# A change to a kernel

A Trainium2 kernel in raw Bass. Each change is traced through the code before it is run; then its result is given, and at the end why.

## The inputs

From the reference program:

~~~python
kernel_name = 'mk_recurrent_d2_jaxref_r8_9f4800'
~~~

The reference program's inputs, by name, type and shape:

~~~text
L0_attn_in_features: float32 [4, 1024, 128]
L0_attn_W_q: float32 [128, 128]
L0_attn_W_k: float32 [128, 128]
L0_attn_W_v: float32 [128, 128]
L0_attn_W_o: float32 [128, 128]
L0_ffn_W1: float32 [512, 128]
L0_ffn_b1: float32 [512]
L0_ffn_W2: float32 [128, 512]
L0_ffn_b2: float32 [128]
L0_ffn_scale: float32 []
L1_attn_Wq: float32 [128, 128]
L1_attn_Wk: float32 [128, 128]
L1_attn_Wv: float32 [128, 128]
L1_attn_Wg: float32 [128, 128]
L1_ffn_router_w: float32 [8, 128]
L1_ffn_router_b: float32 [8]
L1_ffn_fc1_w: float32 [8, 512, 128]
L1_ffn_fc1_b: float32 [8, 512]
L1_ffn_fc2_w: float32 [8, 128, 512]
L1_ffn_fc2_b: float32 [8, 128]
L1_ffn_layer_scale: float32 [8, 128]
~~~

## The kernel

This version passes the check below. Parts that the changes do not touch are left out, as marked.

~~~python
from contextlib import ExitStack
import numpy as np
import concourse.bass as bass
from concourse import mybir
F32 = mybir.dt.float32
BF16 = mybir.dt.bfloat16
I32 = mybir.dt.int32
ALU = mybir.AluOpType
ACT = mybir.ActivationFunctionType
AX = mybir.AxisListType
P = 128
B, S, D = 4, 1024, 128
H, DH = 16, 8
NT = S // P
NTILES = B * NT
HALF = 512
FF = 512
FC = FF // P
# ... lines 19 to 24 stand in the diff
K_ROWS = {"hi": (0, 3, 5), "mid": (1, 4), "lo": (2,)}
Q_PARTS, K_PARTS = {"hi": 0, "mid": 1, "lo": 2}, {"hi": 2, "mid": 1, "lo": 0}
PAIRED = ((0, slice(0, 3 * DH), slice(0, 3 * DH)), (3 * DH, slice(0, 2 * DH), slice(DH, 3 * DH)),
          (5 * DH, slice(0, DH), slice(2 * DH, 3 * DH)))
NE = 8
N = B * S
# ... lines 31 to 36 left out
BUFS = 3
# ... lines 38 to 56 left out
    def sb(self, name, shape, dt=F32):
        return self.stack.enter_context(self.nc.sbuf_tensor(name, shape, dt))
    def psum(self, name):
        return self.stack.enter_context(self.nc.psum_tensor(name, [P, 8, HALF], F32))
    def sem(self, name):
        return self.stack.enter_context(self.nc.semaphore(name))
def slot_width(slot):
    c, jt = slot
# ... lines 65 to 80 left out
class Groups:
    def __init__(self, m):
        self.q, self.k = m.sb("q_groups", [P, QUADS, 2, S], BF16), m.sb("k_groups", [P, QUADS, 2, S], BF16)
        self.zeroed = m.sem("groups_zeroed")
        self.loaded = [m.sem(f"groups_loaded{s}") for s in range(QUADS)]
# ... lines 86 to 120 left out
    def load_first(self, sp, A, b, s):
        for half in range(2):
            r = slice(ROWS * half, ROWS * half + ROWS0)
            for dst, src in ((self.q, A["q0"]), (self.k, A["k0"])):
                sp.dma_start(dst[r, s], src[b, :, 4 * s + half:4 * s + half + 3:2]).then_inc(self.loaded[s], 16)
    def load_second(self, sp, A, b, s):
        for half in range(2):
            for at, q_rows, k_rows in PAIRED:
                for dst, src, rows in ((self.q, A["q1"], q_rows), (self.k, A["k1"], k_rows)):
                    r = slice(ROWS * half + at, ROWS * half + at + rows.stop - rows.start)
                    sp.dma_start(dst[r, s], src[b, 4 * s + half:4 * s + half + 3:2, rows].rearrange("a r s -> r a s")
                                 ).then_inc(self.loaded[s], 16)
class SecondLayer:
    def __init__(self, m, kept_until):
        self.w_out, self.w_proj, self.w_vg = m.sb("w_outC", [P, D]), m.sb("w_projC", [P, 4, P]), m.sb("w_vgC", [P, 2, P])
        self.w_router, self.b_router = m.sb("w_routerC", [P, NE]), m.sb("b_routerC", [P, NE])
        self.ident, self.same_head = m.sb("identC", [P, P]), m.sb("same_headC", [P, P])
        self.tables = m.sb("tablesC", [P, 4, S])
        self.eps, self.power, self.warm = m.sb("epsC", [P, NT]), m.sb("powC", [P, NT]), m.sb("warmC", [P, NT])
# ... lines 140 to 146 left out
        self.x1, self.xn = m.sb("x1C", [P, NT, D]), m.sb("xnC", [P, NT, D])
# ... lines 148 to 150 left out
    def consts(self):
        return [(self.w_out, "w_outT"), (self.w_proj, "w_proj1"), (self.w_router, "w_routerT"), (self.w_vg, "w_vg1"),
                (self.tables, "tables1"), (self.same_head, "same_head")]
    def load_u(self, sp, A, b):
        sp.dma_start(self.u[:, :, :], A["u"][b + 1].rearrange("(t p) c -> p t c", p=P)).then_inc(self.sems["in_loaded"], 16)
    def load_x(self, sp, A, b):
        sp.dma_start(self.x[:, :, :], A["x"][b].rearrange("(t p) c -> p t c", p=P)).then_inc(self.sems["in_loaded"], 16)
# ... lines 158 to 161 left out
def store_heads(sp, A, x, c, held, stored):
    b, s = divmod(x, QUADS)
    for hq in range(4):
        sp.dma_start(A["o0"][b, 4 * s + hq, :, c * HALF:(c + 1) * HALF], held[VW * hq:VW * hq + 2 * DH, :]).then_inc(stored[c], 16)
class LastParts:
# ... lines 167 to 170 left out
        self.ready, self.stored = m.sem("last_lo_ready"), m.sem("last_parts_stored")
# ... lines 172 to 179 left out
    def store(self, sp, A, name, part):
        for layer, parts in (("q1", Q_PARTS), ("k1", K_PARTS)):
            r, j = DH * parts[name], 0 if layer == "q1" else 1
            sp.dma_start(A[layer][B - 1, :, r:r + DH, :], part[:, j, :]).then_inc(self.stored, 16)
# ... lines 184 to 211 left out
class TokenOrder:
    def __init__(self, m):
        self.causal, self.before, self.rank = m.sb("causalD", [P, P]), m.sb("beforeR", [P, P], BF16), m.sb("rankR", [P, NE])
        self.loaded = m.sem("constR")
    def load(self, sp, A):
        for dst, src in ((self.causal, A["causal"]), (self.before, A["before"]), (self.rank, A["rank"].broadcast_to((P, NE)))):
            sp.dma_start(dst[:, :], src).then_inc(self.loaded, 16)
class ExpertBuffers:
    def __init__(self, m):
        self.ident = m.sb("identE", [P, P])
# ... lines 222 to 225 left out
    def load_ident(self, sp, A):
        sp.dma_start(self.ident[:, :], A["ident"]).then_inc(self.x_in[0], 16)
# ... lines 228 to 242 left out
def split_rows(dst, it, part):
    return one(dst, it)[:, :, DH * part:DH * part + DH, :].rearrange("a h d s -> (a h) d s")
def project_and_ffn(nc, A, groups, kept_until):
    LOW, HIGH = slice(0, P // 2), slice(P // 2, P)
    with Space(nc) as m:
        ps = m.psum("psA")
        ident = m.sb("identA", [P, P])
        cos, sin = m.sb("cosA", [P, S]), m.sb("sinA", [P, S])
        w_proj = m.sb("w_projA", [P, 3, P])
# ... lines 252 to 259 stand in the diff
        xn, xnT = m.sb("xnA", [P, NT, D]), m.sb("xnTA", [P, 2, S])
        terms = m.sb("termsA", [P, 2, 4, HALF])
        roped, rest = m.sb("ropedA", [P, 2, S]), m.sb("restA", [P, 2, S])
        odd = m.sb("oddA", [P, 8])
        w1e, w2e = m.sb("w1eA", [P, FF]), m.sb("w2eA", [P, FC, P])
# ... lines 265 to 278 stand in the diff
        h_done, gelu_done, u_done, u_ready = (m.sem(n) for n in ("h_doneA", "gelu_doneA", "u_doneA", "u_readyA"))
# ... lines 280 to 286 stand in the diff
        with nc.Block() as block:
            @block.sync
            def _(sp):
                def load(b):
                    sp.dma_start(x[:, :, :], A["x"][b].rearrange("(t p) c -> p t c", p=P)).then_inc(x_loaded, 16)
                def store_parts(b, name, part):
                    for j, (layer, rows) in enumerate((("q0", Q_ROWS), ("k0", K_ROWS))):
                        for r in rows[name]:
                            sp.dma_start(A[layer][b, DH * r:DH * r + DH].rearrange("r h s -> (r h) s"),
# ... lines 296 to 301 left out
                for dst, src in consts:
                    sp.dma_start(dst[:], src).then_inc(loaded, 16)
                sp.dma_start(b2[:, :], A["b2"].broadcast_to((P, D))).then_inc(loaded, 16)
                sp.dma_start(scale[:, :], A["scale"].broadcast_to((P, 1))).then_inc(loaded, 16)
                groups.load_masks(sp, A)
                sp.wait_ge(ready, 4)
                for i, n in enumerate(("q0", "k0")):
                    for b in range(B):
                        sp.dma_start(A[n][b, AUG:ROWS0].rearrange("r h s -> (r h) s"), aug[:, i, :]).then_inc(aug_stored, 16)
                sp.wait_ge(xn_ready, NT)
                load(1)
                for b in range(B):
                    if b + 2 < B:
                        sp.wait_ge(xn_ready, NT * (b + 2))
# ... lines 316 to 325 left out
                    sp.dma_start(A["v0"][b], vaug[:, b % 2].rearrange("p t h d -> p (t h d)")).then_inc(stored[b % 2], 16)
# ... lines 327 to 334 left out
                for s in range(GROUPS_AHEAD):
                    sp.wait_ge(groups.loaded[s], 64)
            @block.vector
            def _(dve):
# ... lines 339 to 347 left out
                def rope(b, half):
                    dve.wait_ge(roped_ready, 2 * b + half + 1)
                    dve.wait_ge(projected, 2 * b + half + 1)
                    for j in range(2):
                        V.tensor_tensor(terms[:, half, 2 * j, :], ps[:, 4 + j, :], cos[:, halves[half]], ALU.mult)
                        for source, target in ((LOW, HIGH), (HIGH, LOW)):
                            ins = V.tensor_tensor(terms[target, half, 2 * j + 1, :], ps[source, 4 + j, :], sin[source, halves[half]],
                                                  ALU.mult)
                    ins.then_inc(terms_ready, 1)
# ... lines 357 to 372 stand in the diff
                    if half == 0 and b >= 2:
                        dve.wait_ge(stored[b % 2], 16 * STORES * (b // 2))
                    dve.wait_ge(u_done, 2 * b + half + 1)
                    V.tensor_tensor(u[:, b % 2, fours[half], :], ps[:, 6 + half, :].rearrange("p (t c) -> p t c", c=D),
                                    b2[:, None, :].broadcast_to((P, 4, D)), ALU.add).then_inc(u_ready, 1)
                V.memset(eps[:, :], LN_EPS).then_inc(ready, 1)
# ... lines 379 to 383 left out
                groups.clear(V, groups.k)
                dve.wait_ge(loaded, 16 * (len(consts) + 2))
# ... lines 386 to 394 stand in the diff
                        add_bias(b - 1, 1)
                        weights(b)
                    rope(b, 1)
                def read_early(first, last):
                    for n in range(first, last):
# ... lines 400 to 406 left out
            def _(pool):
                pool.sem_inc(roped_ready, 2)
                def deviation(b):
                    pool.wait_ge(moments, NT * (b + 1))
                    nc.gpsimd.tensor_scalar(shift[:, :], mom[:, :, 0], -1.0, None, ALU.mult).then_inc(shift_ready, 1)
                    nc.gpsimd.tensor_tensor(var[:, :], mom[:, :, 1], eps[:, :], ALU.add).then_inc(var_ready, 1)
# ... lines 413 to 417 left out
                def rope(b, half):
                    pool.wait_ge(terms_ready, 2 * b + half + 1)
                    for j in range(2):
                        ins = nc.gpsimd.tensor_tensor(roped[:, j, halves[half]], terms[:, half, 2 * j, :],
                                                      terms[:, half, 2 * j + 1, :], ALU.add)
                    ins.then_inc(roped_ready, 1)
# ... lines 424 to 437 left out
                nc.gpsimd.memset(vaug[:, :, :, :, :], 1.0).then_inc(ready, 1)
                for b in range(B):
# ... lines 440 to 443 left out
                    rope(b, 1)
# ... lines 445 to 448 left out
            def _(act):
                def normalise(b):
                    act.wait_ge(shift_ready, 2 * b + 2)
# ... lines 452 to 457 stand in the diff
                        nc.scalar.copy(xnT[:, b % 2, halves[half]], ps[:, 4 + half, :]).then_inc(xnT_ready, 1)
                def keep_v(b):
                    if b >= 2:
                        act.wait_ge(stored[b % 2], 16 * STORES * (b // 2))
                    for half in range(2):
                        act.wait_ge(v_done, 2 * b + half + 1)
                        nc.scalar.copy(vaug[:, b % 2, fours[half], :, 0:DH].rearrange("p t h d -> p (t h) d"),
                                       ps[:, 6 + half, :].rearrange("p (g d) -> p g d", d=DH)).then_inc(v_kept, 1)
# ... lines 466 to 471 left out
                def gelu(b, half):
                    for c in range(FC):
                        act.wait_ge(h_done, 2 * FC * b + FC * half + c + 1)
# ... lines 475 to 494 stand in the diff
                        if b >= 1:
                            act.wait_ge(stored[(b + 1) % 2], 16 * STORES * ((b + 1) // 2))
                        first_part(b + 1, 0)
            @block.tensor
            def _(pe):
                def turn_rows(b):
                    for t in range(NT):
                        pe.wait_ge(xn_ready, NT * b + t + 1)
# ... lines 503 to 513 stand in the diff
                    ins.then_inc(projected, 1)
                def values(b):
                    for t in range(NT):
                        ins = nc.tensor.matmul(ps[:, 6 + t // 4, (t % 4) * P:(t % 4) * P + P], xnT[:, b % 2, t * P:t * P + P],
                                               w_proj[:, 2, :], start=True, stop=True)
                        if t % 4 == 3:
                            ins.then_inc(v_done, 1)
                def two_maxima(n):
                    if n == 0:
                        pe.wait_ge(groups.masks_loaded, 48)
                        pe.wait_ge(groups.loaded[0], 64)
                    if n == 2:
                        pe.wait_ge(terms_ready, 2 * B)
# ... lines 527 to 529 left out
                def feed_forward(b, half):
                    first = 2 * FC * b + FC * half
                    for c in range(FC):
                        if b == B - 1 and half == 1:
                            two_maxima(8 + 2 * c)
                        if first + c >= 2:
# ... lines 536 to 541 stand in the diff
                            two_maxima(16 * half + 2 * t)
                        for c in range(FC):
                            if t == 0:
                                pe.wait_ge(gelu_done, first + c + 1)
                            ins = nc.tensor.matmul(ps[:, 6 + half, t * P:t * P + P], hT[:, c, t * P:t * P + P],
                                                   w2e[:, c, :], start=(c == 0), stop=(c == FC - 1))
# ... lines 548 to 566 stand in the diff
                    if b + 1 < B:
                        pe.wait_ge(terms_ready, 2 * b + 3)
                        project(b + 1, 1)
                        pe.wait_ge(u_ready, 2 * b + 2)
                        values(b + 1)
def attention(nc, A, groups, second, kept_until):
# ... lines 573 to 580 left out
    AHEAD, DELAY = 16, 4
    RING, BANKS = 4, 3
    LAG, DEEP = 5, 16
    def stream(x):
        first = [(x + 2, g) for g in range(AHEAD)]
        after = [(x + 1, g) for g in range(AHEAD, UNITS)] + first[:DELAY] + [(x + 1, None)] + first[DELAY:]
# ... lines 587 to 601 left out
    with Space(nc) as m:
        ps = m.psum("psB")
        mxb = [ps[:, i, :] for i in range(RING)]
        st = [ps[:, i, :] for i in (4, 5, 6, 2, 3)]
        pv = ps[:, 7, :]
        ident, g2 = second.ident, second.sems
        choose, hide, hide_later = groups.masks
        q, k, in_loaded = groups.q, groups.k, groups.loaded
        mx, mx2 = groups.mx, groups.mx2
        neg = m.sb("negB", [64, 2, P], BF16)
# ... lines 612 to 618 stand in the diff
        out_kept, out_stored = m.sem("out_keptB"), kept_until.heads_stored
        max_done, max_read, combined, split = groups.max_done, groups.max_read, m.sem("combinedB"), m.sem("splitB")
        neg_placed = [m.sem(f"neg_placedB{p}") for p in range(2)]
        LOADS, PLACED, STORED = 16 * 5, 16 * 2, HEAD_STORES
        SCALED, PROJECT_AT, TURN_AT = QUADS + 3, 2, 20
        halves = [slice(HALF * i, HALF * i + HALF) for i in range(2)]
        fours = [slice(4 * i, 4 * i + 4) for i in range(2)]
        half = [slice(ROWS * i, ROWS * i + ROWS) for i in range(2)]
        with nc.Block() as block:
            @block.sync
# ... lines 629 to 636 stand in the diff
                                     neg[32 * part:32 * part + 32, x % 2, :]).then_inc(neg_placed[x % 2], 16)
                def store(x, c):
                    sp.wait_ge(out_kept, 2 * x + c + 1)
                    store_heads(sp, A, x, c, out[c], out_stored)
                def load_dens(b):
                    for c in range(2):
                        sp.wait_ge(out_stored[c], STORED * QUADS * (b + 1))
                    sp.dma_start(second.den[:, b, :], A["o0"][b, :, DH, :].rearrange("h (c i) -> h c i", i=P)
# ... lines 645 to 649 left out
                sp.dma_start(ident[:, :], A["ident"]).then_inc(loaded, 16)
# ... lines 651 to 659 left out
                for x in range(NQ):
                    if x == 1:
                        for dst, src in second.consts():
                            sp.dma_start(dst[:], A[src]).then_inc(g2["const"], 16)
                        sp.dma_start(second.b_router[:, :], A["b_router"].broadcast_to((P, NE))).then_inc(g2["const"], 16)
# ... lines 665 to 672 left out
                    else:
# ... lines 674 to 681 left out
                        sp.wait_ge(g2["xn_ready"], NT)
# ... lines 683 to 695 left out
            def _(dve):
# ... lines 697 to 719 left out
                dve.wait_ge(g2["in_loaded"], 32)
# ... lines 721 to 725 left out
                x1, gate, xn, stat, mom, rstd = second.x1, second.gate, second.xn, second.stat, second.mom, second.rstd
# ... lines 727 to 731 left out
                for part, t4 in enumerate(fours):
                    dve.wait_ge(g2["x1_half"], part + 1)
                    nc.vector.tensor_tensor(x1[:, t4, :], x1[:, t4, :], second.x[:, t4, :], ALU.add).then_inc(g2["x1_ready"], 1)
# ... lines 735 to 743 left out
                for t in range(NT):
                    nc.vector.tensor_scalar(xn[:, t, :], x1[:, t, :], mom[:, t, 0:1], rstd[:, t:t + 1],
# ... lines 746 to 751 stand in the diff
                    pool.dma_start(A["slot_x"][e * SLOTS:(e + 1) * SLOTS, :].rearrange("(t p) c -> p t c", p=P),
                                 empty[:, :, :]).then_inc(slots_cleared, 16)
# ... lines 754 to 756 left out
                def split_maxima(x):
# ... lines 758 to 762 left out
                    nc.gpsimd.tensor_copy(top[:, par, :], lower).then_inc(split, 1)
                    pool.wait_ge(split, 4 * x + 2)
                    nc.gpsimd.tensor_copy(upper, top[:, par, :]).then_inc(split, 1)
                    nc.gpsimd.tensor_tensor(lower, lower, top[:, par, :], ALU.subtract).then_inc(split, 1)
                kept_until.wait_rows(pool)
                for x in range(NQ):
                    split_maxima(x)
                    if x == 0:
                        pool.wait_ge(emptied, 2)
                    if x < NE:
# ... lines 773 to 775 left out
                nc.gpsimd.tensor_tensor(second.var[:, :], second.mom[:, :, 1], second.eps[:, :], ALU.add).then_inc(g2["var_ready"], 1)
# ... lines 777 to 779 left out
            def _(act):
                def keep(x, c):
# ... lines 782 to 784 left out
                    nc.scalar.copy(out[c][:, :], pv).then_inc(out_kept, 1)
                act.wait_ge(g2["in_loaded"], 16)
# ... lines 787 to 789 left out
                for x in range(NQ):
                    for e, (j, heads) in enumerate(steps):
# ... lines 792 to 796 left out
                        nc.scalar.activation(probs[:, n % DEEP, 0:w], st[ring_of(n)][:, 0:w], ACT.Exp,
                                             scale=DH ** -0.5).then_inc(exp_done, 1)
# ... lines 799 to 808 left out
            def _(pe):
                def turn_over(x):
# ... lines 811 to 817 stand in the diff
                    n = place_of[x, g]
                    s = x % QUADS
                    if n >= RING:
                        pe.wait_ge(max_read, n - RING + 1)
                    if g == 0 and x >= GROUPS_AHEAD:
                        pe.wait_ge(in_loaded[s], LOADS * (x // QUADS + 1))
                    return groups.fill_maximum(nc, s, units[g], mxb[n % RING], max_done)
                def for_products(x, e):
                    j, heads = steps[e]
                    c, jt = slots[j]
# ... lines 828 to 836 left out
                    def score(i):
                        hq = heads[i]
# ... lines 839 to 851 left out
                def products(x, j):
                    c, jt = slots[j]
# ... lines 854 to 856 left out
                    if x < GROUPS_AHEAD and j == 0:
                        pe.wait_ge(in_loaded[s], LOADS)
                    if jt == 0 and x + c:
                        pe.wait_ge(out_kept, 2 * x + c)
# ... lines 861 to 867 stand in the diff
                def due(x, j):
                    at = last_step[j] + LAG
# ... lines 870 to 880 left out
                def turn_rows():
                    for t in range(NT):
                        pe.wait_ge(g2["xn_ready"], t + 1)
# ... lines 884 to 914 left out
def between_layers(nc, A, groups, L, second, order, kept_until, last_parts):
    with Space(nc) as m:
        ps = m.psum("psC")
        ident, tables, w_proj, w_vg, w_out = second.ident, second.tables, second.w_proj, second.w_vg, second.w_out
        w_router, b_router, same_head = second.w_router, second.b_router, second.same_head
        eps, power, den, rden = second.eps, second.power, second.den, second.rden
        oT, scale, x, u, gate, headT, x1 = second.oT, second.scale, second.x, second.u, second.gate, second.headT, second.x1
        stat, mom, held, var, rstd, xn, xnT = (second.stat, second.mom, second.held, second.var, second.rstd, second.xn, second.xnT)
# ... lines 923 to 941 left out
        with nc.Block() as block:
            @block.sync
            def _(sp):
# ... lines 945 to 950 left out
                sp.dma_start(den[:, B - 1, :], A["o0"][B - 1, :, DH, :].rearrange("h (c i) -> h c i", i=P)).then_inc(g["den_loaded"], 16)
# ... lines 952 to 954 left out
                def pair(it, last):
# ... lines 956 to 978 left out
                    for i in range(2):
# ... lines 980 to 986 left out
                        if not last or i == 0:
                            sp.wait_ge(g["xn_ready"], count[i]["xn_ready"])
                            sp.dma_start(x1_out[i][0], x1[:, :, :]).then_inc(g["x1_stored"], 16)
                            sp.dma_start(x1_out[i][1], xn[:, :, :]).then_inc(g["x1_stored"], 16)
# ... lines 991 to 1007 left out
            def _(dve):
# ... lines 1009 to 1017 left out
                def residual(at):
                    dve.wait_ge(g["gated"], at(1, 1))
                    dve.wait_ge(g["in_loaded"], at(LOADS, LOADS))
# ... lines 1021 to 1025 left out
                    for half, t4 in enumerate(fours):
                        dve.wait_ge(g["x1_half"], at(2, half + 1))
                        nc.vector.tensor_tensor(x1[:, t4, :], x1[:, t4, :], x[:, t4, :], ALU.add).then_inc(g["x1_ready"], 1)
# ... lines 1029 to 1037 left out
                    nc.vector.tensor_scalar(var[:, :], mom[:, :, 1], LN_EPS, None, ALU.add).then_inc(g["var_ready"], 1)
                    nc.vector.tensor_scalar(shift[:, :], mom[:, :, 0], -1.0, None, ALU.mult).then_inc(g["shift_ready"], 1)
                def pair(it, last):
                    for i in range(2):
                        at, ahead = turn(it, i), turn(it, i + 1)
                        def rope(half):
                            dve.wait_ge(g["roped_ready"], at(2, half + 1))
                            dve.wait_ge(g["projected"], at(2, half + 1))
                            for j in range(4):
                                ins = nc.vector.tensor_tensor(terms[:, half, j, :], ps[:, 2 + j, :], tables[:, j, halves[half]],
                                                              ALU.mult)
                            ins.then_inc(g["terms_ready"], 1)
# ... lines 1050 to 1060 left out
                        nc.vector.tensor_tensor(L[:, NT * b:NT * b + NT, :], ps[:, 0, 0:NT * NE].rearrange("p (t e) -> p t e", e=NE),
                                                b_router[:, None, :].broadcast_to((P, NT, NE)),
                                                ALU.add).then_inc(g["logits_ready"], 1)
# ... lines 1064 to 1073 left out
            def _(pool):
# ... lines 1075 to 1083 left out
                def pair(it, last):
                    for i in range(2):
                        at = turn(it, i)
                        def rope(half):
                            pool.wait_ge(g["terms_ready"], at(2, half + 1))
                            if it + i:
                                pool.wait_ge(g["inter_done"], at(2, half - 1))
                            for j, ready in ((1, "k_roped"), (0, "roped_ready")):
                                nc.gpsimd.tensor_tensor(roped[:, j, halves[half]], terms[:, half, 2 * j, :],
                                                        terms[:, half, 2 * j + 1, :], ALU.add).then_inc(g[ready], 1)
# ... lines 1094 to 1162 left out
            def _(pe):
# ... lines 1164 to 1178 left out
                def project(b, half):
                    for j in range(4):
                        if b and half == 0 and j >= 2:
                            pe.wait_ge(g["inter_kept"], 2 * b + j - 2)
                        ins = nc.tensor.matmul(ps[:, 2 + j, :], w_proj[:, j, :], xnT[:, b % 2, halves[half]], start=True, stop=True)
                    ins.then_inc(g["projected"], 1)
# ... lines 1185 to 1246 left out
def routing(nc, A, m, counts, L, order):
    TK = 2 * NTILES
    before, rank, loaded = order.before, order.rank, order.loaded
# ... lines 1250 to 1256 left out
    first = m.sb("firstR", [P, 2, NTILES])
# ... lines 1258 to 1284 left out
        V = nc.vector
# ... lines 1286 to 1398 left out
class LastBanks:
    def __init__(self, m):
        self.out, self.sums = m.sb("outD", [P, BANKS_KEPT, HALF]), m.sb("sumsD", [P, QUADS, 4 * (NT - 1)])
    def store_inside(self, sp, A, g, stored):
        b, s, first = g // QUADS, g % QUADS, 4 * (g % 2)
        for hq in range(4):
# ... lines 1405 to 1416 left out
def retention(nc, A, groups, L, order, expert, kept_until, last_parts, last_banks):
# ... lines 1418 to 1421 left out
    AHEAD = 4
# ... lines 1423 to 1430 left out
        half = (i + 1) % 2
# ... lines 1432 to 1435 left out
    with Space(nc) as m:
        ps = m.psum("psD")
# ... lines 1438 to 1440 left out
        causal, loaded = order.causal, order.loaded
        ones = m.sb("onesD", [P, VW])
        q, k, in_loaded = groups.q, groups.k, groups.loaded
# ... lines 1444 to 1465 left out
        with nc.Block() as block:
# ... lines 1467 to 1618 left out
            def _(pe):
# ... lines 1620 to 1636 left out
                def piece_part(n, s, i):
# ... lines 1638 to 1643 left out
                    else:
                        hq, t = units[i]
# ... lines 1646 to 1679 left out
                for beat in range(AHEAD + 3 * BANKS + 2):
                    g, j = divmod(beat, SLOTS_D)
                    b, s = divmod(g, QUADS)
                    if g < NQ:
# ... lines 1684 to 1689 left out
                        hq, t = wide[j]
# ... lines 1691 to 1710 left out
def experts_and_finish(nc, A, groups, expert, kept_until, last_parts, last_banks):
# ... lines 1712 to 1715 left out
    with Space(nc) as m:
        ps = m.psum("psE")
        turned_bank = ps[:, 0:2, :].rearrange("p b f -> p (b f)")
        last_at = [ps[:, bank, 0:P] for bank in (6, 7, 0, 1, 5)]
        ident, x, fc1, fc2, b1, b2, ls = expert.ident, expert.x, expert.fc1, expert.fc2, expert.b1, expert.b2, expert.ls
        x_in, w_in = expert.x_in, expert.w_in
        warm = m.sb("warmE", [P, 1])
        to = m.sb("toE", [P, 2, SLOT_TILES], I32)
# ... lines 1724 to 1748 left out
        WEIGHTS, RETS, SENT, DEN_STEPS, RET_STEPS = 16 * 5, 16 * 5, 16 * SLOT_TILES, 4, 9
        with nc.Block() as block:
# ... lines 1751 to 1883 left out
            def _(dve):
                V = nc.vector
                V.memset(warm[:, :], 0.0).then_inc(den_step, 1)
                def add_retention(b):
# ... lines 1888 to 1890 left out
                    V.tensor_tensor(outT[:, :], inter[:, b % 2, :], intra[:, b % 2, :], ALU.add).then_inc(summed, 1)
                def denominators(b):
                    first = DEN_STEPS * b + 1
# ... lines 1894 to 1898 left out
                    dve.wait_ge(den_step, first + 1)
                    later = den[:, 1:NT, :].rearrange("p t (q h) -> p t q h", h=4)
                    V.tensor_tensor(later, later, sums[:, b % 2].rearrange("p q u h -> p u q h"), ALU.add).then_inc(den_step, 1)
                    dve.wait_ge(den_step, first + 2)
                    V.tensor_scalar(den[:, :, :], den[:, :, :], 1.0, 50000.0, ALU.max, ALU.min).then_inc(den_step, 1)
                    dve.wait_ge(den_step, first + 3)
# ... lines 1905 to 1914 left out
                def mean_squares(b):
                    first = RET_STEPS * b
                    dve.wait_ge(ret_read, 2 * b + 2)
                    V.tensor_tensor(sq[:, :, :], ret[:, :, :], ret[:, :, :], ALU.mult).then_inc(ret_step, 1)
                    dve.wait_ge(ret_step, first + 1)
                    V.tensor_reduce(ms[:, :], sq[:, :, :].rearrange("p t (h d) -> p (t h) d", d=DH), AX.X,
                                    ALU.add).then_inc(ret_step, 1)
                    dve.wait_ge(ret_step, first + 2)
                    V.tensor_scalar(ms[:, :], ms[:, :], 1.0 / DH, RMS_EPS, ALU.mult, ALU.add).then_inc(ret_step, 1)
                def gate_retention(b):
                    first = RET_STEPS * b
                    dve.wait_ge(root_ready, b + 1)
                    V.reciprocal(rms[:, :], root[:, :]).then_inc(ret_step, 1)
                    dve.wait_ge(ret_step, first + 4)
                    V.tensor_tensor(square[:, :], rms[:, :], rms[:, :], ALU.mult).then_inc(ret_step, 1)
                    dve.wait_ge(ret_step, first + 5)
                    V.tensor_tensor(square[:, :], square[:, :], ms[:, :], ALU.mult).then_inc(ret_step, 1)
                    dve.wait_ge(ret_step, first + 6)
                    V.tensor_scalar(square[:, :], square[:, :], -0.5, 1.5, ALU.mult, ALU.add).then_inc(ret_step, 1)
                    dve.wait_ge(ret_step, first + 7)
                    V.tensor_tensor(rms[:, :], rms[:, :], square[:, :], ALU.mult).then_inc(ret_step, 1)
                    dve.wait_ge(ret_step, first + 8)
                    V.tensor_tensor(normed[:, :, :].rearrange("p t (h d) -> p (t h) d", d=DH),
                                    ret[:, :, :].rearrange("p t (h d) -> p (t h) d", d=DH),
                                    rms[:, :, None].broadcast_to((P, NT * H, DH)), ALU.mult).then_inc(ret_step, 1)
# ... lines 1940 to 1942 left out
                def add_bias(e, part):
# ... lines 1944 to 1949 left out
                    V.tensor_tensor(y[:, t4, :], ps[:, 6 + part, 0:n * D].rearrange("p (t c) -> p t c", c=D),
                                    b2[:, e % BUFS, None, :].broadcast_to((P, n, D)), ALU.add).then_inc(y_biased, 1)
                def weigh(e, part):
# ... lines 1953 to 1965 left out
                    for t in range(t4.start, t4.stop):
                        V.scalar_tensor_tensor(z[:, e % 2, t, :], scaled[:, t, :], x[:, e % BUFS, t, D:D + 1], shared[:, e % 2, t, :],
                                               ALU.mult, ALU.add).then_inc(z_ready, 1)
                def last_expert():
                    e = NE - 1
                    i, at, first = e % BUFS, e % 2, 2 * e
# ... lines 1972 to 1977 left out
                    for t in range(SLOT_TILES):
                        dve.wait_ge(y_done, first + t + 1)
                        V.tensor_tensor(y[:, t, :], last_at[t], b2[:, i, :], ALU.add).then_inc(y_biased, 1)
                        dve.wait_ge(y_biased, first + t + 1)
                        V.tensor_tensor(scaled[:, t, :], y[:, t, :], ls[:, i, :], ALU.mult).then_inc(y_scaled, 1)
                        dve.wait_ge(y_scaled, first + t + 1)
                        V.scalar_tensor_tensor(z[:, at, t, :], scaled[:, t, :], x[:, i, t, D:D + 1], shared[:, at, t, :],
                                               ALU.mult, ALU.add).then_inc(z_ready, 1)
# ... lines 1986 to 2002 left out
                def join(b):
                    dve.wait_ge(rows_in[b], rows_before[b] + 32)
                    V.tensor_tensor(rows[0][:, b], rows[0][:, b], rows[1][:, b], ALU.add).then_inc(moe_ready, 1)
                def result(b):
# ... lines 2007 to 2010 left out
                    for half, t4 in enumerate(fours):
                        dve.wait_ge(prod_ready, 2 * b + half + 1)
                        V.tensor_tensor(res[:, b, t4, :], rows[1][:, b, t4, :], x1[:, b, t4, :], ALU.add).then_inc(done, 1)
# ... lines 2014 to 2032 left out
def constants():
# ... lines 2034 to 2036 left out
    d = np.arange(DH)
    sign = np.where(d % 2 == 0, -1.0, 1.0)
    ang0 = np.minimum(i, 255)[:, None] * (10000.0 ** (-2.0 * (d // 2) / DH))[None, :]
    rows = lambda a: np.tile(a.T, (H, 1))
    ang1 = i[:, None] * np.repeat(1.0 / 10000.0 ** np.linspace(0.0, 1.0, DH // 2), 2)[None, :]
    decay = np.log(1.0 - 2.0 ** (-5.0 - np.arange(H, dtype=f)))
    norm = 1.0 / np.sqrt(np.cumsum(np.exp(decay[:, None] * i[None, :]), axis=1))
    qs = np.repeat(np.exp(decay[:, None] * i) * norm, DH, axis=0)
# ... lines 2045 to 2053 stand in the diff
    hide_later = np.where(p[None, None, :] < row, MASKED, 0.0)
    return {
        "ident": np.eye(P, dtype=np.float32), "identb": np.eye(P).astype(bf16),
        "choose": choose.astype(bf16), "hide": hide.astype(bf16),
        "hide_later": hide_later.astype(bf16),
# ... lines 2059 to 2065 stand in the diff
        "token": (np.arange(2)[None, None, :, None] * N + np.arange(B)[:, None, None, None] * S
                  + np.arange(NT)[None, None, None, :] + p[None, :, None, None] * NT).reshape(B, P, 2 * NT).astype(np.float32),
        "rank": (NE - np.arange(NE, dtype=np.float32))[None, :],
    }
def layouts(inp):
    t = {k: np.ascontiguousarray(np.asarray(v)) for k, v in inp.items()}
    swap = np.arange(D) ^ 1
    by_part = np.arange(D).reshape(H, DH // 2, 2).transpose(2, 1, 0).reshape(-1)
# ... lines 2074 to 2077 left out
    return {
# ... lines 2079 to 2081 left out
        "b1c": t["L0_ffn_b1"].reshape(FC, P).T, "b2": t["L0_ffn_b2"][None, :],
        "scale": t["L0_ffn_scale"].reshape(1, 1),
        "w_outT": t["L0_attn_W_o"].T,
        "w_proj1": np.stack([q1, q1[:, swap], k1, k1[:, swap]], axis=1), "w_vg1": np.stack([v1, g1], axis=1),
        "w_routerT": t["L1_ffn_router_w"].T, "b_router": t["L1_ffn_router_b"][None, :],
        "fc1T": t["L1_ffn_fc1_w"].transpose(0, 2, 1),
        "fc2T": t["L1_ffn_fc2_w"].transpose(0, 2, 1).reshape(NE, FC, P, D).transpose(0, 2, 1, 3),
        "fc1_b": t["L1_ffn_fc1_b"].reshape(NE, FC, P).transpose(0, 2, 1),
# ... lines 2090 to 2096 stand in the diff
    "q1": ([B, H, 3 * DH, S], BF16), "k1": ([B, H, 3 * DH, S], BF16),
    "o1": ([B, H, DH, S], F32), "diag": ([B, QUADS, NT, 4 * P], F32), "sums": ([B, QUADS, P, 4 * (NT - 1)], F32),
    "slot_x": ([ALL_SLOTS, ROW], F32), "back": ([2 * N, D], F32),
}
def build(nc, arrays):
    A = {n: nc.dram_tensor(n, a.shape, mybir.dt.from_np(a.dtype), kind="ExternalInput").ap() for n, a in arrays.items()}
    for n, (shape, dt) in SCRATCH.items():
        A[n] = nc.dram_tensor(n, shape, dt).ap()
# ... lines 2105 to 2114 left out
~~~

## The check

Each version is built for the chip and then run in the instruction-level simulator with its race detector on. The run must end, and the outputs must be finite and agree with the reference within bounds. A version can fail by a data race, a semaphore race, a deadlock, NaN or inf, wrong values, a read of memory that it has not written, or a refusal by the build. The simulator fills memory that was never written with NaN and refuses most reads of bytes that still belong to an earlier tile.

## Change 1, to the kernel above

~~~diff
--- before.py
+++ after.py
@@ -19,6 +19,7 @@
 QUADS = H // 4
 ROWS = 64
 VW = 32
+VC = 2 * DH
 AUG = 48
 ROWS0 = AUG + 2
 Q_ROWS = {"hi": (0, 1, 2), "mid": (3, 4), "lo": (5,)}
@@ -252,8 +253,9 @@
         w1, w2 = m.sb("w1A", [P, FF]), m.sb("w2A", [P, FC, P])
         b1, b2 = m.sb("b1A", [P, FC]), m.sb("b2A", [P, D])
         scale = m.sb("scaleA", [P, 1])
-        pick = m.sb("pickA", [P, 8, P])
+        first = m.sb("firstA", [P, 8 * D])
         eps, power = m.sb("epsA", [P, NT]), m.sb("powA", [P, NT])
+        warm = m.sb("warmA", [P, NT])
         x = m.sb("xA", [P, NT, D])
         stat, mom, held = m.sb("statA", [P, NT, 6]), m.sb("momA", [P, NT, 2]), m.sb("heldA", [P, 1])
         var, rstd, shift = m.sb("varA", [P, NT]), m.sb("rstdA", [P, NT]), m.sb("shiftA", [P, NT])
@@ -265,14 +267,14 @@
         hT = m.sb("hTA", [P, FC, HALF])
         aug = m.sb("augA", [2 * H, 2, S], BF16)
         hi, mid, lo = (m.sb(n, [P, 2, 2, S], BF16) for n in ("hiA", "midA", "loA"))
-        vaug = m.sb("vaugA", [P, 2, NT, H, VW])
+        vaug = m.sb("vaugA", [P, 2, NT, H, VC])
         u = m.sb("uA", [P, 2, NT, D])
         loaded, ready = m.sem("constA"), m.sem("initA")
         x_loaded, stats, moments = m.sem("x_loadedA"), m.sem("statsA"), m.sem("momentsA")
         var_ready, rstd_ready, shift_ready, xn_ready = (m.sem(n) for n in ("var_readyA", "rstd_readyA", "shift_readyA", "xn_readyA"))
         turned, xnT_ready = m.sem("turnedA"), m.sem("xnT_readyA")
         projected, v_done, v_kept = m.sem("projectedA"), m.sem("v_doneA"), m.sem("v_keptA")
-        outer_done, odd_ready, w_ready = m.sem("outer_doneA"), m.sem("odd_readyA"), m.sem("w_readyA")
+        first_moved, odd_ready, w_ready = m.sem("first_movedA"), m.sem("odd_readyA"), m.sem("w_readyA")
         terms_ready, roped_ready = m.sem("terms_readyA"), m.sem("roped_readyA")
         hi_ready, rest_ready = m.sem("hi_readyA"), m.sem("rest_readyA")
         mid_ready, lo_ready = m.sem("mid_readyA"), m.sem("lo_readyA")
@@ -280,7 +282,7 @@
         stored, aug_stored = kept_until.rows_stored, m.sem("aug_storedA")
         STORES = 15
         early_banks = [ps[:, i, :] for i in (0, 1, 4, 5)]
-        consts = [(ident, A["ident"]), (w_proj, A["w_proj0"]), (pick, A["pick"]), (cos, A["cos0"]), (sin, A["sin0"]),
+        consts = [(ident, A["ident"]), (w_proj, A["w_proj0"]), (cos, A["cos0"]), (sin, A["sin0"]),
                   (w1, A["w1T"]), (w2, A["w2T"]), (b1, A["b1c"])]
         halves = [slice(half * HALF, half * HALF + HALF) for half in range(2)]
         fours = [slice(4 * half, 4 * half + 4) for half in range(2)]
@@ -357,16 +359,16 @@
                 def weights(b):
                     dve.wait_ge(xnT_ready, 2 * b + 1)
                     V.tensor_scalar(odd[:, :], xnT[:, b % 2, 2:18:2], scale[:, 0:1], None, ALU.mult).then_inc(odd_ready, 1)
-                    dve.wait_ge(outer_done, b + 1)
+                    dve.wait_ge(first_moved, 32 * (b + 1))
                     if b:
                         dve.wait_ge(u_done, 2 * b)
                     dve.wait_ge(odd_ready, b + 1)
                     for j in range(4):
                         c = slice(j * P, j * P + P)
-                        V.scalar_tensor_tensor(w1e[:, c], ps[:, 0, c], odd[:, j:j + 1], w1[:, c], ALU.mult, ALU.add)
+                        V.scalar_tensor_tensor(w1e[:, c], first[:, c], odd[:, j:j + 1], w1[:, c], ALU.mult, ALU.add)
                     for j in range(4):
                         o = slice(j * 32, j * 32 + 32)
-                        ins = V.scalar_tensor_tensor(w2e[:, :, o], ps[:, 1, j * P:j * P + P].rearrange("p (r q) -> p q r", q=FC),
+                        ins = V.scalar_tensor_tensor(w2e[:, :, o], first[:, HALF + j * P:HALF + j * P + P].rearrange("p (r q) -> p q r", q=FC),
                                                      odd[:, 4 + j:5 + j], w2[:, :, o], ALU.mult, ALU.add)
                     ins.then_inc(w_ready, 1)
                 def add_bias(b, half):
@@ -386,9 +388,9 @@
                 for b in range(B):
                     if b:
                         add_bias(b - 1, 0)
-                    rope(b, 0)
                     if b == 0:
                         weights(b)
+                    rope(b, 0)
                     if b + 1 < B:
                         statistics(b + 1)
                     if b:
@@ -452,6 +454,14 @@
                     for t in range(NT):
                         nc.scalar.activation(xn[:, t, :], x[:, t, :], ACT.Identity, bias=shift[:, t:t + 1],
                                              scale=rstd[:, t:t + 1]).then_inc(xn_ready, 1)
+                        if t == 1:
+                            act.wait_ge(xn_ready, NT * b + 1)
+                            act.dma_start(A["first"][b].rearrange("o (j c) -> (o j) c", c=D), xn[1:17:2, 0, :]).then_inc(first_moved, 16)
+                def spread_first(b):
+                    act.wait_ge(first_moved, 32 * b + 16)
+                    if b:
+                        act.wait_ge(w_ready, b)
+                    act.dma_start(first[:, :], A["first"][b].broadcast_to((P, 8 * D))).then_inc(first_moved, 16)
                 def columns(b):
                     for half in range(2):
                         act.wait_ge(turned, 2 * b + half + 1)
@@ -475,20 +485,25 @@
                         if half == 1 and c == 0:
                             act.wait_ge(u_done, 2 * b + 1)
                         nc.scalar.activation(hT[:, c, :], ps[:, 2 + c % 2, :], ACT.Gelu, bias=b1[:, c:c + 1]).then_inc(gelu_done, 1)
+                act.wait_ge(ready, 1)
+                nc.scalar.activation(warm[:, :], eps[:, :], ACT.Gelu)
                 normalise(0)
+                spread_first(0)
                 columns(0)
                 act.wait_ge(ready, 5)
                 act.wait_ge(loaded, 16 * (len(consts) + 2))
                 for b in range(B):
                     keep_v(b)
+                    gelu(b, 0)
                     if b == 0:
                         first_part(0, 0)
-                    gelu(b, 0)
                     if b + 1 < B:
                         normalise(b + 1)
                         columns(b + 1)
                     first_part(b, 1)
                     second_part(b, 0)
+                    if b + 1 < B:
+                        spread_first(b + 1)
                     second_part(b, 1)
                     gelu(b, 1)
                     if b + 1 < B:
@@ -503,11 +518,6 @@
                         ins = nc.tensor.transpose(ps[:, 4 + t // 4, (t % 4) * P:(t % 4) * P + P], xn[:, t, :], ident[:, :])
                         if t % 4 == 3:
                             ins.then_inc(turned, 1)
-                def outer(b):
-                    for j in range(8):
-                        ins = nc.tensor.matmul(ps[:, j // 4, (j % 4) * P:(j % 4) * P + P], pick[:, j, :], xn[:, 0, :],
-                                               start=True, stop=True)
-                    ins.then_inc(outer_done, 1)
                 def project(b, half):
                     for j in range(2):
                         ins = nc.tensor.matmul(ps[:, 4 + j, :], w_proj[:, j, :], xnT[:, b % 2, halves[half]], start=True, stop=True)
@@ -536,6 +546,9 @@
                             pe.wait_ge(gelu_done, first + c - 1)
                         nc.tensor.matmul(ps[:, 2 + c % 2, :], w1e[:, c * P:c * P + P], xnT[:, b % 2, halves[half]],
                                          start=True, stop=True).then_inc(h_done, 1)
+                    if b == half == 0:
+                        pe.wait_ge(terms_ready, 1)
+                        project(0, 1)
                     pe.wait_ge(v_kept, 2 * b + half + 1)
                     for t in range(4):
                         if b == B - 1:
@@ -548,19 +561,15 @@
                     ins.then_inc(u_done, 1)
                 pe.wait_ge(loaded, 16 * (len(consts) + 2))
                 turn_rows(0)
-                outer(0)
                 pe.wait_ge(xnT_ready, 2)
                 project(0, 0)
                 values(0)
-                pe.wait_ge(terms_ready, 1)
-                project(0, 1)
                 for b in range(B):
                     pe.wait_ge(w_ready, b + 1)
                     feed_forward(b, 0)
                     if b + 1 < B:
                         pe.wait_ge(terms_ready, 2 * b + 2)
                         turn_rows(b + 1)
-                        outer(b + 1)
                         pe.wait_ge(xnT_ready, 2 * b + 4)
                         project(b + 1, 0)
                     feed_forward(b, 1)
@@ -612,7 +621,7 @@
         parts, top = m.sb("partsB", [P, 2, 2, 32]), m.sb("topB", [P, 2, 32], BF16)
         empty = m.sb("emptyB", [P, SLOT_TILES, ROW])
         out = [m.sb("outB", [P, HALF]), second.last_out]
-        v = m.sb("vB", [P, QUADS, NT, 4 * VW])
+        v = m.sb("vB", [P, QUADS, NT * 4 * VC + VW - VC])
         probs = m.sb("probsB", [P, DEEP, HALF])
         loaded, emptied, slots_cleared = m.sem("constB"), m.sem("emptiedB"), kept_until.slots_cleared
         st_done, exp_done, pv_done = (m.sem(n) for n in ("st_doneB", "exp_doneB", "pv_doneB"))
@@ -629,8 +638,8 @@
             def _(sp):
                 def load_values(x):
                     b, s = divmod(x, QUADS)
-                    sp.dma_start(v[:, s, :, :], A["v0"][b].rearrange("p (t f) -> p t f", t=NT)[
-                        :, :, s * 4 * VW:(s + 1) * 4 * VW]).then_inc(in_loaded[s], 16)
+                    sp.dma_start(v[:, s, 0:NT * 4 * VC].rearrange("p (t f) -> p t f", t=NT), A["v0"][b].rearrange(
+                        "p (t f) -> p t f", t=NT)[:, :, s * 4 * VC:(s + 1) * 4 * VC]).then_inc(in_loaded[s], 16)
                 def place(x):
                     for part in range(2):
                         sp.dma_start(q[AUG + part:AUG + part + ROWS + 1:ROWS, x % QUADS, :, :],
@@ -746,6 +755,7 @@
                                             ALU.subtract, ALU.mult).then_inc(g2["xn_ready"], 1)
             @block.gpsimd
             def _(pool):
+                nc.gpsimd.memset(v[:, :, NT * 4 * VC:], 0.0).then_inc(loaded, 1)
                 nc.gpsimd.memset(second.eps[:, :], LN_EPS).then_inc(g2["init"], 1)
                 nc.gpsimd.memset(second.power[:, :], -0.5).then_inc(g2["init"], 1)
                 def clear_rows(e):
@@ -811,7 +821,7 @@
                     n = place_of[x, None]
                     pe.wait_ge(max_read, n - RING + 1)
                     pe.wait_ge(split, 4 * (x + 1))
-                    pe.wait_ge(loaded, 16)
+                    pe.wait_ge(loaded, 16 + 1)
                     nc.tensor.transpose(mxb[n % RING][0:64, 0:P], parts[:, x % 2, :, :].rearrange("p a r -> p (a r)"),
                                         ident[:, :]).then_inc(max_done, 1)
                 def for_maximum(x, g):
@@ -861,7 +871,7 @@
                     for hq in range(4):
                         at, heads = next((e, heads) for e, (jj, heads) in enumerate(steps) if jj == j and hq in heads)
                         to = offset(heads, hq, w)
-                        ins = nc.tensor.matmul(pv[VW * hq:VW * hq + VW, HALF - w:HALF], v[:, s, jt, VW * hq:VW * hq + VW],
+                        ins = nc.tensor.matmul(pv[VW * hq:VW * hq + VW, HALF - w:HALF], v[:, s, VC * (4 * jt + hq):VC * (4 * jt + hq) + VW],
                                                probs[:, (UNITS * x + at) % DEEP, to:to + w], start=(jt == 0),
                                                stop=(j in (3, SLOTS_B - 1)), skip_group_check=True)
                     ins.then_inc(pv_done, 1)
@@ -2045,9 +2055,6 @@
     ks = np.repeat(np.exp(-decay[:, None] * i) * D ** -0.5, DH, axis=0)
     cos1, sin1 = rows(np.cos(ang1)), rows(np.sin(ang1) * sign)
     p = np.arange(P)
-    pick = np.zeros((P, 8, P))
-    for j in range(8):
-        pick[2 * j + 1, j, :] = 1.0
     row = p[:, None, None] % ROWS + ROWS * np.arange(2)[None, :, None]
     choose = np.where(p[None, None, :] == row, 1.0, 0.0)
     hide = np.where(p[None, None, :] > row, MASKED, 0.0)
@@ -2059,7 +2066,6 @@
         "cos0": np.tile(np.repeat(np.cos(ang0).T[0::2], H, axis=0), (2, 1)).astype(np.float32),
         "sin0": np.concatenate([side * np.repeat(np.sin(ang0).T[0::2], H, axis=0) for side in (1.0, -1.0)]).astype(np.float32),
         "tables1": np.stack([cos1 * qs, sin1 * qs, cos1 * ks, sin1 * ks], axis=1).astype(np.float32),
-        "pick": pick.astype(np.float32),
         "same_head": (p[:, None] // DH == p[None, :] // DH).astype(np.float32),
         "causal": (p[None, :] >= p[:, None]).astype(np.float32),
         "before": (p[:, None] < p[None, :]).astype(bf16),
@@ -2090,7 +2096,7 @@
         "fc2_b": t["L1_ffn_fc2_b"], "ls": t["L1_ffn_layer_scale"],
     }
 SCRATCH = {
-    "q0": ([B, ROWS0, H, S], BF16), "k0": ([B, ROWS0, H, S], BF16), "v0": ([B, P, NT * H * VW], F32),
+    "q0": ([B, ROWS0, H, S], BF16), "k0": ([B, ROWS0, H, S], BF16), "v0": ([B, P, NT * H * VC], F32), "first": ([B, 1, 8 * D], F32),
     "u": ([B + 1, S, D], F32), "o0": ([B, H, 2 * DH, S], F32), "rden": ([B, H, S], F32),
     "x1": ([B, P, NT * D], F32), "xn1": ([B, P, NT * D], F32), "v1": ([B, P, NT * D], F32), "g1": ([B, P, NT * D], F32),
     "inter": ([B, P, S], F32),
~~~

### Trace

1. The hunks, in order.
- `VC = 2 * DH` = 16.
- `pickA` becomes `firstA` [P, 1024] (4096 bytes both); `warmA` is new.
- `vaug` takes VC; `outer_done` becomes `first_moved`; `pick` leaves `consts`.
- `weights` reads SBUF `first` instead of PSUM banks 0 and 1; `weights(0)` runs before `rope(0, 0)`.
- ACT gains a store of eight `xn` rows, `spread_first`, a warm Gelu, and a new order of `gelu(b, 0)` and `first_part(0, 0)`.
- PE loses `outer`; `project(0, 1)` moves into `feed_forward(0, 0)`.
- Attention: `v` is [P, 4, 528], loaded by a new pattern; the tail is memset on Pool; the wait is 17; `lhsT` has pitch 16.
- Constants and scratch follow.

2. Does `first` hold what `outer` made? `pick[2j+1, j, :] = 1` broadcast row 2j+1 of `xn[:, 0, :]`. `xn[1:17:2, 0, :]` is partitions 1, 3, ..., 15, eight rows of 128. `A["first"][b]` is [1, 1024], seen as [8, 128], then broadcast to 128 partitions. Row j lands at columns 128j. `first[:, c]` takes j = 0..3, and `HALF + j * P` takes j = 4..7. The values match. The partition step stands in dim 0, as the Trainium skill on SBUF requires of engine operands and its DMA page of DMAs.

3. Can different increments meet the waits on `first_moved`? Store(0) gives 16, `spread_first(0)` waits 16, load(0) gives 32, DVE waits 32. Store(1) is issued in `normalise(1)`, which follows `gelu(0, 0)`. That gelu waits for `h_done` 1, PE waits for `w_ready` 1, and DVE passed 32 first. So store(1) cannot stand in for load(0). Middle trip: `spread_first(1)` waits 48 and `w_ready` 1, the load gives 64, and `normalise(2)` follows `gelu(1, 0)`. Last: store 112, load 128, DVE waits 128. Each count has one meaning.

4. Hazards on the buffers. Store(b) reads `xn`, and `normalise(b + 1)` overwrites it. `spread_first(b)` has waited for 32b + 16 on ACT between the two. The first store waits for `xn_ready >= NT * b + 1`, so tile 0 has landed. The reload of `first` waits for `w_ready, b`, incremented by the last DVE reader. DRAM `first[b]` is read only after its store's full count.

5. Is `eps` written before the warm Gelu? `V.memset(eps...)` increments `ready` and is DVE's first printed memset. The other printed increment is Pool's `vaug` memset; what stands before it is left out. SP's wait for 4 protects `aug`, which fits `vaug` being the fifth, ordered increment. The unseen lines carry that order; the printed ones show no fault.

6. Deadlock around the moved `project(0, 1)`? PE: values(0), `w_ready` 1, four h matmuls paced by gelu, then `terms_ready` 1. DVE: `weights(0)` needs `xnT_ready` 1 and `first_moved` 32, neither dependent on rope; then `rope(0, 0)` needs `roped_ready` 1 (preset to 2) and `projected` 1. ACT: `keep_v(0)` needs `v_done`, already issued by PE. `project(0, 1)` writes banks 4 and 5 after DVE read them. `rope(0, 1)` then sees `projected` 2, and `turn_rows(1)` sees `terms_ready` 2. For b = 1, ACT issues `spread_first(1)` before `gelu(0, 1)`, while DVE waits for `first_moved` 64 and `u_done` 2, both reachable. No cycle appears.

7. Does the 32-wide `lhsT` stay inside? For jt = 7, hq = 3 it starts at 16 * 31 = 496 and ends at 528, the exact width. Output rows 0..15 of each head are its own; rows 16..31 take the next head and are not stored, since `store_heads` takes `2 * DH` rows. For hq = 3 the neighbour is the next jt, loaded by the same DMA. Only columns 512..527 need the memset. Load width per t is 64, matching `4 * VC`.

8. Is the tail ready for PE? `loaded` takes 16 from the ident DMA and 1 from Pool; a wait for 17 needs both. The Trainium skill on DMA advises a dedicated semaphore that is 0 at first DMA use; here Pool may add first. The count still admits only the complete set, so the printed wait is met one way only.

9. What does the Pool memset overwrite when it runs? It is now the first instruction of attention's Pool stream. `kept_until.wait_rows(pool)` stands later, just before `split_maxima(0)`, the first other printed Pool write to a tensor of this `Space`. `stored` is `kept_until.rows_stored`, incremented by stores out of phase A's buffers. Phase A's SP stream ends on `groups.loaded[s]`, with no printed wait for the last batch's row stores. Those DMAs may therefore still read phase A's SBUF.

10. Do the addresses meet? Adding the phase A tensors in order, `aug` starts near 80.9 KB (thousands of bytes), `hi/mid/lo` fill about 85.0 to 109.6, `vaug` to 142.3, `u` to 150.5. `project_and_ffn` does not receive `second`, which suggests it is allocated afterwards, below attention's own tensors. Its printed tensors and the used ones left out (`tables` 16 KB, `x1`, `xn`, `x`, `u`, `xnT`, `gate`, `headT`, scales, denominators) come to roughly 69 to 77 KB. Then `neg`, `parts`, `top`, `empty` and `out` add near 6 KB, so `v` spans about 75 to 91. The four tails, 2112 bytes apart, can fall into `hi`. The exact base rests on left-out lines.

11. Does another order protect it? The neighbouring memsets write `second.eps` and `second.power`, near 21 KB in that layout and clear of the stored buffers. They may safely run early; the new write, in `m.sb("vB")`, differs. Nothing printed orders it after the row stores, while the same queue has that wait a few lines below for its other writes into this space.

12. Weighing: the `first` route, the warm-up, the reordered PE and ACT streams and the 16-wide heads all close. The riskiest access is `memset(v[:, :, NT * 4 * VC:])` ahead of `wait_rows(pool)`. If its bytes overlap phase A's kept rows, an unordered write against DMA reads is the first failure; the estimate makes this somewhat likelier than not. The forecast is a data race, with a pass the alternative if `v` lies below the kept rows.

Verdict before the run: it fails with a data race (chance of passing: 42 in 100).

### Result

The version failed with a data race.

~~~text
RaceCondition: Single-core race (core 0)
WRITE(vB) without proper synchronization with prior op READ(midA) that updates storedA0 to 400, but this WRITE only waited on storedA0 >= 240. The prior op is SDMA packets on HWDGE queue of SP (qSPDynamicHW) engines 0,1,2,3,4,5,6,7,8,9,10,11,12,13,14,15 (#71 on engine 0).
Prior Instruction I-146 :  SP DMACopy out=[dt.bfloat16@q0_set+2162688:[[1024, 128], [1, 1024]]] in=[dt.bfloat16@midA_set:[[4096, 128], [1, 1024]]] queue=qSPDynamicHW mode=Copy oob_is_err=True cce_op=AluOpType.bypass single_packet=False ant_dge_precooked=True  update:S[storedA0]+=16
Current Instruction I-2905 :  PL Memset out=[dt.float32@vB_set+512:[[2112, 128], [528, 4], [1, 16]]] mode=Const constant=0  update:S[constB]++1
~~~

## Trying a fix

Steps 9 to 11 found this fault: I-2905, the Pool memset of `vB` added by the change, overwrites `midA` bytes that SP's store I-146 still reads. That store brings `storedA0` to 400; the memset has waited only for 240. It must follow `kept_until.wait_rows(pool)`.

~~~diff
--- before.py
+++ after.py
@@ -756,5 +756,4 @@
             @block.gpsimd
             def _(pool):
-                nc.gpsimd.memset(v[:, :, NT * 4 * VC:], 0.0).then_inc(loaded, 1)
                 nc.gpsimd.memset(second.eps[:, :], LN_EPS).then_inc(g2["init"], 1)
                 nc.gpsimd.memset(second.power[:, :], -0.5).then_inc(g2["init"], 1)
@@ -776,4 +775,5 @@
                     nc.gpsimd.tensor_tensor(lower, lower, top[:, par, :], ALU.subtract).then_inc(split, 1)
                 kept_until.wait_rows(pool)
+                nc.gpsimd.memset(v[:, :, NT * 4 * VC:], 0.0).then_inc(loaded, 1)
                 for x in range(NQ):
                     split_maxima(x)
~~~

The memset now runs behind the row-store wait that likely covers both `stored` semaphores. PE still needs 16 + 1 on `loaded`, and its wait for `split` in `turn_over(0)` already needs Pool past this point, so no cycle is added. No space changes. The body of `wait_rows` is left out, and a second fault in attention could have been hidden, but a pass is much likelier. Chance of passing: 88 in 100.

The patched version passed the check.

The pass confirms that the memset placed behind `kept_until.wait_rows(pool)` is ordered after the row stores: a cure, with the 16-wide heads kept. It gives up only the early start of that memset. That `wait_rows` covers both `stored` semaphores was a guess at left-out lines, as the forecast marked with "likely"; the pass shows only that its wait suffices in the check. The patched version was not run on a chip. The printed lines show no other place to mend.

## Why change 1 failed

The rule, from the message and the Trainium skill on DMA: only the full completion count shows that a DMA is done, and here leaving the scope did not order the memset after the store. Before the change there was no tail and no such memset, and the printed Pool writes into attention's own tensors stood behind `wait_rows`. On a chip the store could send zeros to `q0`, a real hazard; whether timing would expose it was not run.

The trace in hindsight. Steps 9 and 11 decided it and hold. Step 9 spoke of "the last batch's row stores"; the store that the message names writes batch 2, since its offset 2162688 lies past two batches of 50 * 16 * 1024 = 819200 elements.

Step 10 has a false number: "`vaug` to 142.3" counts the old 32-wide heads. With `VC` the tensor takes 2 * 8 * 16 * 16 * 4 = 16384 bytes, so it ends near 126.0 and `u` near 134.2. Its guess that tails "can fall into `hi`" missed the named tensor, `midA`. By the step's own sums that tensor starts near 93.2, above its range of 75 to 91 for `v`, so the estimate of the base was too low.

Steps 5 and 10 rested on left-out lines. The result settles the overlap; it does not prove each closed step, though the patched version passes with those changes kept.

To carry over. When a new write goes into SBUF bytes that an earlier scope used, check that it is ordered after every DMA store that may still read those bytes, by the writing engine's own wait or by a chain through another engine. Where batches share a semaphore, the wait must cover the last store that reads them. Here the writes to `second.eps` and `second.power`, bytes that no outstanding access touches, may run early.
